# A change to a kernel

A Trainium2 kernel in raw Bass. Each change is traced through the code before it is run; then its result is given, and at the end why.

## The inputs

The reference program's inputs, by name, type and shape:

~~~text
L0_attn_a_x: float32 [16, 256, 128]
L0_attn_a_Wq: float32 [128, 128]
L0_attn_a_bq: float32 [128]
L0_attn_a_Wk: float32 [128, 128]
L0_attn_a_bk: float32 [128]
L0_attn_a_Wv: float32 [128, 128]
L0_attn_a_bv: float32 [128]
L0_attn_a_Wo: float32 [128, 128]
L0_attn_a_bo: float32 [128]
L0_attn_a_rw: float32 [16, 8, 64]
L0_attn_b_Wq: float32 [128, 128]
L0_attn_b_bq: float32 [128]
L0_attn_b_Wk: float32 [128, 128]
L0_attn_b_bk: float32 [128]
L0_attn_b_Wv: float32 [128, 128]
L0_attn_b_bv: float32 [128]
L0_attn_b_Wo: float32 [128, 128]
L0_attn_b_bo: float32 [128]
L0_ffn_wqkv: float32 [2, 128, 1536]
L0_ffn_q_scale: float32 [2, 64]
L0_ffn_k_scale: float32 [2, 64]
L0_ffn_wo: float32 [2, 512, 128]
L0_ffn_ln_g: float32 [2, 128]
L0_ffn_ln_b: float32 [2, 128]
L0_ffn_w1: float32 [2, 128, 682]
L0_ffn_b1: float32 [2, 682]
L0_ffn_w2: float32 [2, 341, 128]
L0_ffn_b2: float32 [2, 128]
~~~

## The kernel

This version passes the check below. Parts that the changes do not touch are left out, as marked.

~~~python
from contextlib import ExitStack, contextmanager
import numpy as np
import concourse.bass as bass
from concourse import mybir
F32 = mybir.dt.float32
F32R = mybir.dt.float32r
BF16 = mybir.dt.bfloat16
ACT = mybir.ActivationFunctionType
ALU = mybir.AluOpType
AX = mybir.AxisListType
P = 128
SEQS, SEQ, DIM = 16, 256, 128
TOK = SEQS * SEQ
PAIR = 2 * SEQ
PAIRS = TOK // PAIR
DEPTH = 2
HEADS, DH, WINDOW = 8, 64, 64
INNER = HEADS * DH
# ... lines 19 to 26 left out
def rotary_tables():
# ... lines 28 to 32 left out
    scale = base[None] ** ((t - SEQ // 2) / (WINDOW // 2))[:, None]
    two = lambda a: np.concatenate([a, a], 1)
    cos, sin, scale = two(np.cos(ang)), two(np.sin(ang)), two(scale)
    sign = np.where(np.arange(DH) < DH // 2, -1.0, 1.0)[None]
    qk_scale = 8.0
    tabs = np.stack([cos * scale * qk_scale, sign * sin * scale * qk_scale, cos / scale, sign * sin / scale], 1)
# ... lines 39 to 56 left out
def load_block(nc, K):
    with nc.Block() as block:
        @block.sync
        def _(sp):
            sp.dma_start(K.ident[:], K.d["c_ident"]).then_inc(K.s.const_in, 16)
            sp.dma_start(K.tok[:], K.d["L0_attn_a_x"].rearrange("b (u p) c -> p (b u) c", p=P)).then_inc(K.s.x_in, 16)
            sp.dma_start(K.rsum[:, 0, 0, 0:2 * P], K.d["c_mask"]).then_inc(K.s.const_in, 16)
            sp.dma_start(K.mean_w[:], K.d["c_mean"]).then_inc(K.s.const_in, 16)
            sp.dma_start(K.cent_w[:], K.d["c_cent"]).then_inc(K.s.const_in, 16)
            sp.wait_ge(K.s.const_in, 16 * 4)
        @block.gpsimd
        def _(pool):
            pool.memset(K.eps[:], EPS_LN)
            pool.memset(K.ssb[:], SS_BIAS)
            pool.memset(K.mhalf[:], -0.5)
            pool.memset(K.rsb[:], float(20.0 * np.log(2.0)))
        @block.tensor
        def _(pe):
            pe.wait_ge(K.s.const_in, 16 * 4)
            pe.wait_ge(K.s.x_in, 16)
            for j in range(PAIRS):
                if j >= 2:
                    pe.wait_ge(K.s.xt_out, j - 1)
                for q in range(4):
                    mm = pe.transpose(K.proj[j % 2][:, q * P:(q + 1) * P], K.tok[:, 4 * j + q, :], K.ident[:])
                mm.then_inc(K.s.xt_done, 1)
        @block.vector
        def _(dve):
            dve.wait_ge(K.s.const_in, 16 * 4)
            dve.tensor_copy(K.mask[:], K.rsum[:, 0, 0, 0:2 * P])
            dve.tensor_copy(K.identb[:], K.ident[:])
            for j in range(PAIRS):
                dve.wait_ge(K.s.xt_done, j + 1)
                dve.tensor_copy(K.X[:, j * PAIR:(j + 1) * PAIR], K.proj[j % 2][:]).then_inc(K.s.xt_out, 1)
def store_block(nc, K):
    with nc.Block() as block:
        @block.vector
        def _(dve):
            for j in range(PAIRS):
                sl = slice(j * PAIR, (j + 1) * PAIR)
                dve.tensor_tensor(K.X[:, sl], K.X[:, sl], K.Y[:, sl], ALU.add).then_inc(K.s.fin_sum, 1)
            for j in range(PAIRS):
                dve.wait_ge(K.s.fin_t, j + 1)
                dve.tensor_copy(K.tok[:, 4 * j:4 * j + 4, :], K.proj[j % 2][:].rearrange("p (q c) -> p q c", c=P)).then_inc(K.s.fin_out, 1)
        @block.tensor
        def _(pe):
            for j in range(PAIRS):
                pe.wait_ge(K.s.fin_sum, j + 1)
                if j >= 2:
                    pe.wait_ge(K.s.fin_out, j - 1)
                for q in range(4):
                    t0 = j * PAIR + q * P
                    mm = pe.transpose(K.proj[j % 2][:, q * P:(q + 1) * P], K.X[:, t0:t0 + P], K.ident[:])
                mm.then_inc(K.s.fin_t, 1)
        @block.sync
        def _(sp):
            out = K.out.rearrange("b (u p) c -> p (b u) c", p=P)
            for j in range(PAIRS):
# ... lines 115 to 138 stand in the diff
                if add_y:
                    pe.wait_ge(S.ln_add, p + 1)
                if p >= 4:
                    pe.wait_ge(S.ln_nrm, PAIRS * n + p - 3)
                pe.matmul(cent[p % 4][:], K.cent_w[:], K.X[:, pair(p)], start=True, stop=True).then_inc(S.ln_cent, 1)
            def variance(p):
                pe.wait_ge(S.ln_sq, PAIRS * n + p + 1)
                if p >= 2:
                    pe.wait_ge(S.ln_log, PAIRS * n + p - 1)
                pe.matmul(var[p % 2][:], K.mean_w[:], K.lnq[:, p % 2], start=True, stop=True).then_inc(S.ln_var, 1)
            centre(0)
            centre(1)
            for p in range(PAIRS):
                if p + 2 < PAIRS:
                    centre(p + 2)
                variance(p)
        @block.scalar
        def _(act):
            act.preload_act_table_set("natural_log_exp_and_others")
            def square(p):
                act.wait_ge(S.ln_cent, PAIRS * n + p + 1)
                if p >= 2:
                    act.wait_ge(S.ln_var, PAIRS * n + p - 1)
                act.activation(K.lnq[:, p % 2], cent[p % 4][:], ACT.Square).then_inc(S.ln_sq, 1)
            def inverse_root(p):
                act.wait_ge(S.ln_var, PAIRS * n + p + 1)
                act.activation(K.lnl[:, p % 2], var[p % 2][:], ACT.Ln, bias=K.eps[:]).then_inc(S.ln_log, 1)
                act.wait_ge(S.ln_log, PAIRS * n + p + 1)
                if p >= 2:
                    act.wait_ge(S.ln_nrm, PAIRS * n + p - 1)
                act.activation(K.lnr[:, p % 2], K.lnl[:, p % 2], ACT.Exp, scale=-0.5).then_inc(S.ln_rstd, 1)
            square(0)
            for p in range(PAIRS):
                if p + 1 < PAIRS:
                    square(p + 1)
                inverse_root(p)
        @block.vector
        def _(dve):
            for p in range(PAIRS):
                m = K.split_n * PAIRS + p
                dve.wait_ge(S.ln_rstd, PAIRS * n + p + 1)
                if split and p >= 2:
                    dve.wait_ge(S.ln_lo, m - 1)
                out = K.lnf[:, p % 2] if split else K.Y[:, pair(p)]
                dve.tensor_tensor(out, cent[p % 4][:], K.lnr[:, p % 2], ALU.mult).then_inc(S.ln_nrm, 1)
                if split:
                    dve.wait_ge(S.ln_nrm, PAIRS * n + p + 1)
# ... lines 186 to 213 stand in the diff
    sp.dma_start(K.stage1[:], d["L0_ffn_w1"][l]).then_inc(S.wm_in, 16)
    sp.dma_start(K.w2[:, 0:2, :], d["L0_ffn_w2"][l, 0:2 * P].rearrange("(c p) n -> p c n", p=P)).then_inc(S.wm_in, 16)
    sp.dma_start(K.w2[0:HID - 2 * P, 2, :], d["L0_ffn_w2"][l, 2 * P:HID]).then_inc(S.wm_in, 16)
# ... lines 217 to 222 left out
def split_mlp_weights(pool, K, n):
    S = K.s
# ... lines 225 to 227 left out
    pool.tensor_tensor(K.w1_lo, K.stage1[:], K.w1_hi.bitcast(F32), ALU.subtract)
TILES = 4 * PAIRS
LEAD = 5
FIRST, LAST = -LEAD - 1, TILES + 2
tokens = lambda t: slice(t * P, (t + 1) * P)
# ... lines 233 to 237 left out
def load_shifted(sp, K, n, q):
    S, b = K.s, q % 2
    src = K.Y[:, q * PAIR:(q + 1) * PAIR]
    if q >= 2:
        sp.wait_ge(S.f_lo, PAIRS * n + q - 1)
    sp.dma_start(K.hs[0:64, b], src[0:64]).then_inc((S.f_h0, S.f_h1)[b], 16)
    sp.dma_start(K.hs[64:128, b].rearrange("p (s t) -> p s t", s=2)[:, :, 1:SEQ],
                 src[64:128].rearrange("p (s t) -> p s t", s=2)[:, :, 0:SEQ - 1]).then_inc((S.f_h0, S.f_h1)[b], 16)
def split_product(pe, K, bank, q, t, w):
    b = q % 2
    pe.matmul(bank, K.hhi[:, b, tokens(t)], K.wqkv_hi[:, w], start=True, stop=False)
    pe.matmul(bank, K.hhi[:, b, tokens(t)], K.wqkv_lo[:, w], start=False, stop=False)
    return pe.matmul(bank, K.hlo[:, b, tokens(t)], K.wqkv_hi[:, w], start=False, stop=True)
def query_key(pe, K, n, j, banks):
    S = K.s
# ... lines 253 to 260 left out
    S = K.s
# ... lines 262 to 265 left out
def times_cos(dve, K, n, j, w, banks):
    S, t, r = K.s, j % 4, j % 2
# ... lines 268 to 270 left out
    return dve.tensor_tensor(heads(K.m1[:, r, w]), heads(banks[w][:]),
                             K.tab[:, t % 2, 2 * w].unsqueeze(1).broadcast_to([P, HEADS, DH]), ALU.mult)
def times_sin(dve, K, n, j, w, banks):
    S, t, r = K.s, j % 4, j % 2
# ... lines 275 to 277 left out
    return dve.tensor_tensor(halves(K.m2[:, r, w]), halves(banks[w][:])[:, :, ::-1],
                             K.tab[:, t % 2, 2 * w + 1].rearrange("p (a d) -> p a d", a=2).unsqueeze(1).broadcast_to(
                                 [P, HEADS, 2, DH // 2]), ALU.mult)
def norms(dve, K, n, j):
    S = K.s
    dve.wait_ge(S.f_sq, 2 * TILES * n + 2 * j + 2)
    dve.tensor_reduce(K.ss16[:], K.sq.rearrange("p w (h d) -> p (w h) d", d=DH), AX.X, ALU.add).then_inc(S.f_ss, 1)
# ... lines 285 to 289 left out
    S = K.s
# ... lines 291 to 295 left out
def high_parts(dve, K, n, q):
    S = K.s
    dve.wait_ge((S.f_h0, S.f_h1)[q % 2], 16 * PAIRS * n + 32 * (q // 2 + 1))
    if q >= 2:
        dve.wait_ge(S.f_v, TILES * n + 4 * (q - 1))
    dve.tensor_copy(K.hhi[:, q % 2], K.hs[:, q % 2]).then_inc(S.f_hi, 1)
def squares(act, K, n, j, banks):
    S = K.s
    for w in range(2):
# ... lines 305 to 307 left out
        act.activation(K.sq[:, w], banks[w][:], ACT.Square).then_inc(S.f_sq, 1)
def keep_values(act, K, n, m, bank):
    S = K.s
# ... lines 311 to 316 left out
    S = K.s
# ... lines 318 to 323 left out
    S, r = K.s, j % 2
# ... lines 325 to 329 left out
def scale(pool, K, n, j):
    S, r = K.s, j % 2
    for w in (1, 0):
        pool.wait_ge(S.f_sum, 2 * TILES * n + 2 * j + w + 1)
        pool.wait_ge(S.f_rn, TILES * n + j + 1)
        pool.tensor_tensor(heads(K.sm[:, r, w]), heads(K.sm[:, r, w]),
                           K.rnt[:, r, w * HEADS:(w + 1) * HEADS].unsqueeze(2).broadcast_to([P, HEADS, DH]),
                           ALU.mult).then_inc(S.f_scl, 1)
def low_parts(pool, K, n, q):
    S = K.s
    pool.wait_ge(S.f_hi, PAIRS * n + q + 1)
    pool.tensor_tensor(K.hlo[:, q % 2], K.hs[:, q % 2], K.hhi[:, q % 2].bitcast(F32), ALU.subtract).then_inc(S.f_lo, 1)
def attention_block(nc, K, n):
# ... lines 343 to 348 stand in the diff
            def middle_values(q):
                b = q % 2
                for s in range(2):
                    sp.wait_ge(S.f_ve, TILES * n + 4 * q + 2 * s + 2)
# ... lines 353 to 360 stand in the diff
                    load_shifted(sp, K, n, q + 2)
# ... lines 362 to 368 stand in the diff
                    pe.wait_ge(S.f_ve, TILES * n + m)
                split_product(pe, K, K.ob[:], m // 4, m % 4, 2).then_inc(S.f_v, 1)
            def scores(i):
                p, c = divmod(i, 4)
                b = p % 2
                if c == 0:
                    pe.wait_ge(S.f_tq, TILES * n + 4 * (p + 1))
                    pe.wait_ge(S.f_tk, TILES * n + 4 * (p + 1))
                for e in range(2):
                    if i >= 1:
                        pe.wait_ge(S.f_ex, 2 * TILES * n + 2 * (i - 1) + e + 1)
                    pe.matmul(K.sc[e][:].rearrange("p (s k) -> p s k", s=2), K.identb[:],
                              K.mask[:].unsqueeze(1).broadcast_to([P, 2, 2 * P]), start=True, stop=False)
                for s in range(2):
                    for w in (1, 0, 3, 2):
                        first = s * SEQ + max(0, w - 1) * WINDOW
                        keys = slice(first, s * SEQ + (w + 1) * WINDOW)
                        rows = slice(s * SEQ + w * WINDOW, s * SEQ + (w + 1) * WINDOW)
                        at = s * SEQ + w // 2 * P
                        for e in range(2):
                            r = slice(e * DH, (e + 1) * DH)
                            mm = pe.matmul(K.sc[e][w % 2 * 64:w % 2 * 64 + 64, at:at + keys.stop - keys.start],
# ... lines 391 to 400 left out
            def attend(i):
# ... lines 402 to 410 left out
                for s in range(2):
                    for k, (q0, q1) in enumerate(((0, P), (P, P + 64), (P + 64, SEQ))):
                        for e in range(2):
                            hc = slice((2 * c + e) * DH, (2 * c + e + 1) * DH)
                            blk = 2 * s + min(k, 1)
                            q = slice(0, P) if k == 0 else slice((k - 1) * 64, k * 64)
                            mm = pe.matmul(K.ob[e * DH:(e + 1) * DH, s * SEQ + q0:s * SEQ + q1],
                                           K.v[:, b, 3 * s + k, hc], K.ptb[:, r, e, blk, q], start=True, stop=True)
# ... lines 419 to 425 left out
            def project(i):
                p, c = divmod(i, 4)
                pe.wait_ge(S.f_ot, TILES * n + i + 1)
# ... lines 429 to 434 stand in the diff
                if 0 <= i < TILES:
                    scores(i)
                if 0 <= i + 3 < TILES:
# ... lines 438 to 442 left out
                if 0 <= i + LEAD - 1 < TILES:
                    turn_tile(i, i + LEAD - 1, 1)
                if 1 <= i <= TILES:
# ... lines 446 to 451 stand in the diff
                for e in range(2):
                    dve.wait_ge(S.f_sc, 2 * TILES * n + 2 * i + e + 1)
                    dve.tensor_reduce(K.nmax[:, e], blocks(K.sc[e][:]), AX.X, ALU.max, negate=True).then_inc(S.f_mx, 1)
            def keep_probabilities(i):
                dve.wait_ge(S.f_pt, 2 * TILES * n + 2 * i + 1)
                if i >= 2:
                    dve.wait_ge(S.f_pv, TILES * n + i - 1)
                dve.tensor_copy(K.ptb[:, i % 2, 0], blocks(pt[0][:])).then_inc(S.f_p0, 1)
# ... lines 460 to 469 stand in the diff
                    times_sin(dve, K, n, j, 0, K.proj)
                if 0 <= i < TILES:
# ... lines 472 to 480 left out
                    inverses(i)
                if 0 <= j - 1 < TILES:
# ... lines 483 to 490 stand in the diff
        def _(act):
            act.preload_act_table_set("natural_log_exp_and_others")
            def exponentials(i):
                r = i % 2
                for e in range(2):
# ... lines 496 to 498 left out
                    for k in range(4):
                        ins = act.activation(K.prob[:, r, e, k], K.sc[e][:, tokens(k)], ACT.Exp,
                                             bias=K.nmax[:, e, k:k + 1], accum_out=K.den[:, r, e, k:k + 1])
                    ins.then_inc(S.f_ex, 1)
            def keep_probabilities(i):
# ... lines 504 to 506 left out
                act.copy(K.ptb[:, i % 2, 1], blocks(pt[1][:])).then_inc(S.f_p1, 1)
            def keep_output(i):
# ... lines 509 to 511 left out
                act.copy(K.ot[:, i % 4], K.ob[:]).then_inc(S.f_ot, 1)
            def inverse_norms(j):
                act.wait_ge(S.f_cl, TILES * n + j + 1)
                act.activation(K.lss[:], K.ssc[:], ACT.Ln, scale=SS_SCALE, bias=K.ssb[:]).then_inc(S.f_ln, 1)
                act.wait_ge(S.f_ln, logarithms(n, j))
# ... lines 517 to 526 stand in the diff
                    keep_probabilities(i - 1)
                if 0 <= i < TILES:
                    exponentials(i)
# ... lines 530 to 536 left out
        def _(pool):
            def normalise(i):
                r = i % 2
                for e in range(2):
# ... lines 541 to 546 stand in the diff
                    normalise(i - 1)
                if 0 <= j - 1 < TILES:
                    scale(pool, K, n, j - 1)
                if i % 4 == 1 and 1 <= i and i // 4 + 2 < PAIRS:
# ... lines 551 to 558 stand in the diff
def mlp_block(nc, K, n):
    S = K.s
    NM = len(HID_CHUNKS)
    UPS = NM * PAIRS
    cent = (K.pt[0], K.pt[1], K.sc[0], K.sc[1])
    var = (K.ss, K.ob)
    pair = lambda p: slice(p * PAIR, (p + 1) * PAIR)
    with nc.Block() as block:
        @block.sync
        def _(sp):
            for k, (p0, p1) in enumerate(SHIFTS):
                c0, c1 = p0 * PAIR, p1 * PAIR
                sp.dma_start(K.shifted[0:64, c0:c1], K.Y[0:64, c0:c1]).then_inc(S.g_h[k], 16)
                sp.dma_start(K.shifted[64:128, c0:c1].rearrange("p (s t) -> p s t", t=SEQ)[:, :, 1:SEQ],
                             K.Y[64:128, c0:c1].rearrange("p (s t) -> p s t", t=SEQ)[:, :, 0:SEQ - 1]).then_inc(S.g_h[k], 16)
            if (n + 1) % DEPTH:
                load_attention_weights(sp, K, n + 1)
                for q in range(2):
                    sp.wait_ge(S.ff_y, PAIRS * n + q + 1)
                    load_shifted(sp, K, n + 1, q)
        @block.gpsimd
        def _(pool):
# ... lines 581 to 588 stand in the diff
                    sums(pool, K, n + 1, j)
                    pool.wait_ge(S.f_cl, TILES * (n + 1) + j + 1)
                    pool.tensor_tensor(K.rnt[:, j % 2], K.ssc[:], K.mhalf[:].broadcast_to([P, 2 * HEADS]), ALU.pow).then_inc(S.f_rn, 1)
                    if j < LEAD - 1:
                        scale(pool, K, n + 1, j)
        @block.tensor
        def _(pe):
            def centre(p):
                for k, (p0, p1) in enumerate(SHIFTS):
                    if p == p0:
                        pe.wait_ge(S.g_h[k], 32 * n + 32)
                if p == 0:
                    pe.wait_ge(S.g_z, n + 1)
                if p >= 4:
                    pe.wait_ge(S.g_t, PAIRS * n + p - 3)
                pe.matmul(cent[p % 4][:], K.cent_w[:], K.shifted[:, pair(p)], start=True, stop=True).then_inc(S.g_ct, 1)
            def variance(p):
                pe.wait_ge(S.g_sq, PAIRS * n + p + 1)
                if p >= 2:
                    pe.wait_ge(S.g_ln, PAIRS * n + p - 1)
                pe.matmul(var[p % 2][:], K.mean_w[:], K.lnq[:, p % 2], start=True, stop=True).then_inc(S.g_var, 1)
            def up(x):
# ... lines 611 to 615 left out
                for side in (1, 0):
                    bank = (K.proj if side else K.sc)[x % 2]
# ... lines 618 to 635 left out
            centre(0)
            centre(1)
            for p in range(PAIRS):
                if p + 2 < PAIRS:
                    centre(p + 2)
                variance(p)
            def early(x):
# ... lines 643 to 652 stand in the diff
                    if s == 2:
                        pe.wait_ge(S.f_ve, TILES * (n + 1) + 3)
                    else:
                        pe.wait_ge(S.f_tq, TILES * (n + 1) + s - 2)
                    transposes(pe, K, n + 1, s - 2, 1, K.ss)
                if 2 <= s < LEAD + 1 and r == 2:
                    pe.wait_ge(S.f_tk, TILES * (n + 1) + s - 1)
                    transposes(pe, K, n + 1, s - 2, 0, K.ss)
            for x in range(UPS):
# ... lines 662 to 664 left out
                if (n + 1) % DEPTH:
                    early(x)
            down(UPS - 1)
            if (n + 1) % DEPTH:
                early(UPS)
        @block.scalar
        def _(act):
            act.preload_act_table_set("natural_log_exp_and_others")
            def square(p):
                act.wait_ge(S.g_ct, PAIRS * n + p + 1)
                if p >= 2:
                    act.wait_ge(S.g_var, PAIRS * n + p - 1)
                act.activation(K.lnq[:, p % 2], cent[p % 4][:], ACT.Square).then_inc(S.g_sq, 1)
            def inverse_root(p):
                act.wait_ge(S.g_var, PAIRS * n + p + 1)
                act.activation(K.lnl[:, p % 2], var[p % 2][:], ACT.Ln, bias=K.eps[:]).then_inc(S.g_ln, 1)
                act.wait_ge(S.g_ln, PAIRS * n + p + 1)
                if p >= 2:
                    act.wait_ge(S.g_t, PAIRS * n + p - 1)
                act.activation(K.lnr[:, p % 2], K.lnl[:, p % 2], ACT.Exp, scale=-0.5).then_inc(S.g_rs, 1)
            def gelu(x):
# ... lines 686 to 690 left out
                act.activation(K.gl[0:hn, x % 2], K.proj[x % 2][0:hn, :], ACT.Gelu,
                               bias=K.colb[0:hn, 2 * m + 1:2 * m + 2]).then_inc(S.gl, 1)
            square(0)
            for p in range(PAIRS):
                if p + 1 < PAIRS:
                    square(p + 1)
                inverse_root(p)
            act.preload_act_table_set("gelu_and_others")
            for x in range(UPS + 1):
                if x < UPS:
                    gelu(x)
                if (n + 1) % DEPTH:
# ... lines 703 to 705 left out
                    if x in (11, 12, 13):
                        keep_values(act, K, n + 1, x - 11, K.ss)
                    if r == 2 and 2 <= s < LEAD + 1:
                        keep_queries(act, K, n + 1, s - 2, K.ss)
        @block.vector
        def _(dve):
            def normal(p):
                dve.wait_ge(S.g_rs, PAIRS * n + p + 1)
                dve.scalar_tensor_tensor(K.normed[:, pair(p)], cent[p % 4][:], K.colp[:, 0:1], K.lnr[:, p % 2],
                                         ALU.mult, ALU.mult).then_inc(S.g_t, 1)
            def split(p):
# ... lines 717 to 720 left out
                dve.tensor_scalar(K.ghi[:, b], K.normed[:, pair(p)], K.colp[:, 1:2], None, ALU.add).then_inc(S.g_hi, 1)
                dve.wait_ge(S.g_hi, PAIRS * n + p + 1)
                dve.scalar_tensor_tensor(K.glo[:, b], K.normed[:, pair(p)], K.colp[:, 1:2], K.ghi[:, b].bitcast(F32),
                                         ALU.add, ALU.subtract).then_inc(S.g_lo, 1)
            def gate(x):
# ... lines 726 to 731 left out
                dve.scalar_tensor_tensor(K.u[0:hn, x % 2], K.sc[x % 2][0:hn, :], K.colb[0:hn, 2 * m:2 * m + 1],
                                         K.gl[0:hn, x % 2], ALU.add, ALU.mult).then_inc(S.u, 1)
            def residual(p):
                dve.wait_ge(S.dn, UPS * n + NM * (p + 1))
                dve.scalar_tensor_tensor(K.Y[:, pair(p)], K.ob[:], K.colp[:, 2:3], K.Y[:, pair(p)], ALU.add, ALU.add).then_inc(S.ff_y, 1)
# ... lines 737 to 770 left out
def linear_attention_block(nc, K, A):
    S = K.s
# ... lines 773 to 775 left out
    with nc.Block() as block:
        @block.gpsimd
        def _(pool):
            pool.memset(A.bd[:], 0.0).then_inc(S.a_zero, 1)
            pool.memset(A.k2[:], 0.0)
            pool.memset(A.v[:], 1.0)
            pool.memset(A.eps[:], A_EPS)
        @block.sync
        def _(sp):
            for k, name in enumerate(("Wq", "Wk", "Wv", "Wo")):
                sp.dma_start(A.w[:, k], d["L0_attn_a_" + name]).then_inc(S.a_in, 16)
            for k, name in enumerate(("bq", "bk", "bo")):
                sp.dma_start(A.b[:, k:k + 1], d["L0_attn_a_" + name].rearrange("(p o) -> p o", o=1)).then_inc(S.a_in, 16)
            sp.dma_start(A.bv[:], d["L0_attn_a_bv"].partition_broadcast(P)).then_inc(S.a_in, 16)
            sp.dma_start(A.hm[:], d["c_hm"]).then_inc(S.a_in, 16)
            sp.wait_ge(S.a_zero, 1)
            for h in range(A_HEADS):
                sp.dma_start(A.bd[h * A_DK:(h + 1) * A_DK, h % 4 * A_F:(h % 4 + 1) * A_F], d["L0_attn_a_rw"][h]).then_inc(S.a_in, 16)
        @block.vector
        def _(dve):
            dve.wait_ge(S.a_in, 16 * (9 + A_HEADS))
            dve.tensor_copy(A.w_hi[:], A.w[:, 0:3]).then_inc(S.a_whi, 1)
            dve.wait_ge(S.a_whi, 1)
            dve.tensor_tensor(A.w_lo[:], A.w[:, 0:3], A.w_hi[:].bitcast(F32), ALU.subtract)
    with nc.Block() as block:
        @block.tensor
        def _(pe):
# ... lines 803 to 907 left out
        def _(act):
            act.preload_act_table_set("natural_log_exp_and_others")
            def keep(g, w):
# ... lines 911 to 913 left out
                act.activation((A.q, A.k)[w][:, g % 2], proj[:], ACT.Identity, bias=A.b[:, w:w + 1]).then_inc(S.a_qk, 1)
# ... lines 915 to 923 left out
            def inverse(g):
                act.wait_ge(S.a_o, 2 * g + 2)
                act.activation(A.lnd[:], den[:], ACT.Ln, bias=A.eps[:]).then_inc(S.a_ln, 1)
# ... lines 927 to 929 left out
                act.activation(A.rd[:], A.lnd[:], ACT.Exp, scale=-1.0).then_inc(S.a_rd, 1)
# ... lines 931 to 948 left out
        def _(pool):
            for g in range(PAIRS):
                for x in range(4):
                    a, jp = divmod(x, 2)
                    for kk in range(2):
                        j = 2 * jp + kk
                        part = A.kp[:, 2 * a:2 * a + 2, j * 256:(j + 1) * 256]
                        pool.wait_ge(S.a_kr, 8 * g + 2 * x + kk + 1)
                        pool.tensor_tensor(part, part, A.eps[:].unsqueeze(2).broadcast_to([P, 2, 256]), ALU.add).then_inc(S.a_ke, 1)
        @block.vector
        def _(dve):
# ... lines 960 to 986 left out
            def divide(g):
# ... lines 988 to 990 left out
                dve.tensor_tensor(A.on[:], num[:], A.rd[:], ALU.mult).then_inc(S.a_on, 1)
            def residual(g):
                sl = slice(g * PAIR, (g + 1) * PAIR)
                dve.wait_ge(S.a_w, g + 1)
                dve.scalar_tensor_tensor(K.X[:, sl], num[:], A.b[:, 2:3], K.X[:, sl], ALU.add, ALU.add).then_inc(S.a_x, 1)
# ... lines 996 to 1027 left out
def column_attention_block(nc, K, B):
    S = K.s
# ... lines 1030 to 1033 left out
    with nc.Block() as block:
        @block.gpsimd
        def _(pool):
            pool.memset(B.rd[:], 0.0)
            pool.memset(B.ks[:].bitcast(F32), 0.0)
        @block.sync
        def _(sp):
            for k, name in enumerate(("Wq", "Wk", "Wv", "Wo")):
                sp.dma_start(B.w[:, k], d["L0_attn_b_" + name]).then_inc(S.b_in, 16)
            for k, name in enumerate(("bq", "bk")):
                for x in range(B_DH):
                    sp.dma_start(B.b[x * B_G:(x + 1) * B_G, k:k + 1],
                                 d["L0_attn_b_" + name].rearrange("(g x o) -> x g o", x=B_DH, o=1)[x], allow_slow_non_contiguous=True).then_inc(S.b_in, 16)
            for k, name in enumerate(("bv", "bo")):
                sp.dma_start(B.b[:, 2 + k:3 + k], d["L0_attn_b_" + name].rearrange("(p o) -> p o", o=1)).then_inc(S.b_in, 16)
            sp.dma_start(B.sel[:], d["c_sel"]).then_inc(S.b_in, 16)
            sp.dma_start(B.dm[:], d["c_dm"]).then_inc(S.b_in, 16)
        @block.vector
        def _(dve):
            dve.wait_ge(S.b_in, 16 * 24)
            by_x = lambda w: w.rearrange("p j (x g) -> p j x g", g=B_G)
            by_g = lambda w: w.rearrange("p j (g x) -> p j x g", x=B_DH)
            dve.tensor_copy(by_x(B.w_hi[:, 0:2]), by_g(B.w[:, 0:2])).then_inc(S.b_whi, 1)
            dve.tensor_copy(B.w_hi[:, 2], B.w[:, 2]).then_inc(S.b_whi, 1)
            dve.tensor_scalar(B.bs[:], B.b[:, 0:2], B_SCALE, None, ALU.mult)
            dve.wait_ge(S.b_whi, 2)
            dve.tensor_tensor(by_x(B.w_lo[:, 0:2]), by_g(B.w[:, 0:2]), by_x(B.w_hi[:, 0:2].bitcast(F32)), ALU.subtract)
            dve.tensor_tensor(B.w_lo[:, 2], B.w[:, 2], B.w_hi[:, 2].bitcast(F32), ALU.subtract)
    bank = lambda g, j: score_banks[j] if g == 0 else K.ob
    with nc.Block() as block:
        @block.sync
        def _(sp):
# ... lines 1066 to 1093 left out
        def _(pool):
            def parts(g):
                for j in range(2):
# ... lines 1097 to 1101 left out
                    pool.tensor_tensor(B.lo[:, j], B.full[:, j], B.hi[:, j].bitcast(F32), ALU.subtract).then_inc(S.b_lo, 1)
# ... lines 1103 to 1119 left out
        def _(pe):
# ... lines 1121 to 1193 left out
        def _(dve):
            def keep(g, j):
                dve.wait_ge(S.b_proj, 3 * g + j + 1)
                if j == 2:
                    dve.tensor_scalar(K.Y[:, g * PAIR:(g + 1) * PAIR], bank(g, j)[:], B.b[:, 2:3], None, ALU.add).then_inc(S.b_full, 1)
# ... lines 1199 to 1201 left out
                dve.tensor_scalar(B.full[:, j], bank(g, j)[:], B_SCALE, B.bs[:, j:j + 1], ALU.mult, ALU.add).then_inc(S.b_full, 1)
            def maxima(q, G, h):
                for n, c in enumerate(B_HALVES[h]):
                    dve.wait_ge(S.b_sc, 16 * q + 4 * G + 2 * h + n + 1)
                    dve.tensor_reduce(B.nm[:, 4 * (G % 2) + c], score_banks[c][:].rearrange("p (b a) -> p b a", b=2),
                                      AX.X, ALU.max, negate=True).then_inc(S.b_mx, 1)
# ... lines 1208 to 1218 left out
            def widen(q):
# ... lines 1220 to 1222 left out
                for ah in range(2):
                    src = K.pt[0][:, ah * P:(ah + 1) * P].rearrange("p (c k) -> p c k", k=32)[:, :, 0:4]
                    ins = dve.tensor_tensor(B.z[:, ah].rearrange("p (c k t) -> p c k t", c=4, k=4),
                                            src.unsqueeze(3).broadcast_to([P, 4, 4, B_T]),
                                            B.dm[:].unsqueeze(1).unsqueeze(1).broadcast_to([P, 4, 4, B_T]), ALU.mult)
                ins.then_inc(S.b_z, 1)
            def weigh(q):
# ... lines 1230 to 1233 left out
                dve.tensor_tensor(B.o[:], K.pt[0][:, SEQ:2 * SEQ], K.Y[:, q * SEQ:(q + 1) * SEQ], ALU.mult).then_inc(S.b_o, 1)
            def residual(q):
                sl = slice(q * SEQ, (q + 1) * SEQ)
                dve.wait_ge(S.b_wo, q + 1)
                dve.scalar_tensor_tensor(K.X[:, sl], K.pt[0][:, 0:SEQ], B.b[:, 3:4], K.X[:, sl], ALU.add, ALU.add).then_inc(S.b_x, 1)
# ... lines 1239 to 1263 left out
        def _(act):
            act.preload_act_table_set("exp_and_others")
            for q in range(SEQS):
                for G in range(4):
                    for h in range(2):
                        for n, c in enumerate(B_HALVES[h]):
# ... lines 1270 to 1273 left out
                            for bt in range(2):
                                act.activation(B.E[:, slot, bt], score_banks[c][:, bt * SEQ:(bt + 1) * SEQ], ACT.Exp,
                                               bias=B.nm[:, slot, bt:bt + 1], accum_out=B.dn[:, slot, bt:bt + 1]).then_inc(S.b_ex, 1)
class Semaphores:
    def __init__(self, new):
# ... lines 1279 to 1286 left out
        self.ln_cent = new("ln_cent")
        self.ln_sq = new("ln_sq")
        self.ln_var = new("ln_var")
        self.ln_log = new("ln_log")
        self.ln_rstd = new("ln_rstd")
        self.ln_nrm = new("ln_nrm")
        self.ln_hi = new("ln_hi")
# ... lines 1294 to 1303 stand in the diff
        self.f_lo = new("f_lo")
        self.f_q = new("f_q")
        self.f_sq = new("f_sq")
# ... lines 1307 to 1394 left out
def ffn(nc, K, rep):
    with ExitStack() as ctx:
        def sb(name, shape, dt=F32):
            return ctx.enter_context(nc.sbuf_tensor(f"ffn{rep}_" + name, shape, dt))
        K.wqkv_hi = sb("wqkv_hi", [P, 3, INNER], F32R)
        K.wqkv_lo = sb("wqkv_lo", [P, 3, INNER], F32R)
        K.w1_hi = sb("w1_hi", [P, 6 * P], F32R)[:, 0:2 * HID]
        K.w1_lo = sb("w1_lo", [P, 6 * P], F32R)[:, 0:2 * HID]
        K.wo = sb("wo", [P, CHUNKS, P])
        K.w2 = sb("w2", [P, 3, P])
        K.colb = sb("colb", [P, 6])
        K.cols = sb("cols", [P, 4, DH])
        K.tab = sb("tab", [P, 2, 4, DH])
        K.hhi = sb("hhi", [P, 2, PAIR], F32R)
        K.hlo = sb("hlo", [P, 2, PAIR], F32R)
        K.v = sb("v", [P, 2, 6, INNER])
        K.ss16 = sb("ss16", [P, 2 * HEADS])
        K.ssc = sb("ssc", [P, 2 * HEADS])
        K.lss = sb("lss", [P, 2 * HEADS])
        K.rnt = sb("rnt", [P, 2, 2 * HEADS])
        K.nmax = sb("nmax", [P, 2, 4])
        K.den = sb("den", [P, 2, 2, 4])
        K.rden = sb("rden", [P, 2, 2, 4])
        K.prob = sb("prob", [P, 2, 2, 4, P])
        K.ptb = sb("ptb", [P, 2, 2, 4, P])
        K.ot = sb("ot", [P, CHUNKS, PAIR])
        K.m1, K.m2, K.sm = K.pa, K.pb, K.rsum
        K.sq, K.hs = K.rn[:, 0], K.rn[:, 1]
        K.qT = sb("qT", [P, 2, CHUNKS, PAIR])
        K.kT = sb("kT", [P, 2, CHUNKS, PAIR])
        K.normed, K.shifted = (x[:].rearrange("p b c t -> p (b c t)") for x in (K.qT, K.kT))
        K.stage = K.v[:].rearrange("p a b c -> p (a b c)")
        K.rot = K.stage[:, 3 * INNER:4 * INNER].rearrange("p (a b d) -> p a b d", a=2, b=4)
# ... lines 1428 to 1436 stand in the diff
def linear_attention(nc, K):
    with ExitStack() as ctx:
        def sb(name, shape, dt=F32):
            return ctx.enter_context(nc.sbuf_tensor("linear_" + name, shape, dt))
        A = Bag()
        A.w = sb("w", [P, 4, P])
        A.b = sb("b", [P, 3])
        A.eps = sb("eps", [P, 1])
# ... lines 1445 to 1449 left out
        A.q = sb("q", [P, 2, PAIR])
        A.k = sb("k", [P, 2, PAIR])
        A.v = sb("v", [P, 2, 4, A_M, 32])
        A.kp = sb("kp", [P, 4, A_HEADS * A_F])
        A.qp = sb("qp", [P, 2, A_M, PAIR])
        A.kvs = sb("kvs", [P, PAIR])
        A.k2 = sb("k2", [P, 2, 2, A_M, 32])
        A.lnd = sb("lnd", [P, PAIR])
        A.rd = sb("rd", [P, PAIR])
        A.on = sb("on", [P, PAIR])
        linear_attention_block(nc, K, A)
def column_attention(nc, K):
    with ExitStack() as ctx:
# ... lines 1463 to 1470 left out
        B.full = sb("full", [P, 2, PAIR])
        B.hi = sb("hi", [P, 2, PAIR], F32R)
        B.lo = sb("lo", [P, 2, PAIR], F32R)
# ... lines 1474 to 1488 left out
def split_parts(nc, K, stage):
    with nc.sbuf_tensor(stage + "_HI", [P, TOK], F32R) as K.HI, nc.sbuf_tensor(stage + "_LO", [P, TOK], F32R) as K.LO:
        yield
def build(nc, d, out):
    with ExitStack() as ctx:
        K = Bag()
        K.d, K.out = d, out
        K.s = Semaphores(lambda name: ctx.enter_context(nc.semaphore(name)))
# ... lines 1497 to 1500 left out
        K.X = sb("X", [P, TOK])
        K.Y = sb("Y", [P, TOK])
        K.tok = K.Y[:].rearrange("p (j c) -> p j c", c=P)
        K.ident = sb("ident", [P, P])
        K.identb = sb("identb", [P, P], BF16)
        K.mask = sb("mask", [P, 2 * P], BF16)
        K.mean_w = sb("mean_w", [P, P])
        K.cent_w = sb("cent_w", [P, P])
        K.eps = sb("eps", [P, 1])
        K.ssb = sb("ssb", [P, 1])
        K.mhalf = sb("mhalf", [P, 1])
        K.rsb = sb("rsb", [P, 1])
        K.colp = sb("colp", [P, 3])
        K.rn = sb("rn", [P, 2, 2, PAIR])
        K.pa = sb("pa", [P, 2, 2, PAIR])
        K.pb = sb("pb", [P, 2, 2, PAIR])
        K.rsum = sb("rsum", [P, 2, 2, PAIR])
        K.lnq, K.lnl, K.lnr, K.lnf = K.pb[:, 0], K.pb[:, 1], K.rsum[:, 0], K.rsum[:, 1]
        K.proj = [ps("proj0"), ps("proj1")]
        K.sc = [ps("sc0"), ps("sc1")]
        K.pt = [ps("pt0"), ps("pt1")]
        K.ss, K.ob = ps("ss"), ps("ob")
# ... lines 1523 to 1545 left out
~~~

## The check

Each version is built for the chip and then run in the instruction-level simulator with its race detector on. The run must end, and the outputs must be finite and agree with the reference within bounds. A version can fail by a data race, a semaphore race, a deadlock, NaN or inf, wrong values, a read of memory that it has not written, or a refusal by the build. The simulator fills memory that was never written with NaN and refuses most reads of bytes that still belong to an earlier tile. The race detector takes semaphore waits and drains, with what follows from them, as order. Queue order serves between TensorE's matmuls and transposes, except in the row-tile case below; on another engine it does not order a compute instruction's write after an earlier compute instruction's read, whatever the distance. It also counts as data races, when nothing orders them, two engines on one PSUM bank and 32-partition quadrant, reads included; two matmuls from different row tiles of one tiling mode into one bank and quadrant; and two Pool instructions in which different Q7 cores both read or both write the same 16 partitions, the cores being counted from each operand's start partition. A wait on an engine's compute instruction covers its earlier compute instructions. Most reads of SBUF or PSUM bytes last written under another tensor's name are refused, padding included.

## Change 1, to the kernel above

~~~diff
--- before.py
+++ after.py
@@ -115,24 +115,17 @@
                 sp.wait_ge(K.s.fin_out, j + 1)
                 sp.dma_start(out[:, 4 * j:4 * j + 4, :], K.tok[:, 4 * j:4 * j + 4, :]).then_inc(K.s.stored, 16)
             sp.wait_ge(K.s.stored, 16 * PAIRS)
-def norm_block(nc, K, n, add_y=False, split=False, layer=None):
+def norm_block(nc, K, n, add_y=False, split=False):
     S = K.s
     cent = (K.pt[0], K.pt[1], K.sc[0], K.sc[1])
     var = (K.ss, K.ob)
     pair = lambda p: slice(p * PAIR, (p + 1) * PAIR)
     with nc.Block() as block:
-        if layer is not None:
-            @block.sync
-            def _(sp):
-                load_attention_weights(sp, K, layer)
         @block.gpsimd
         def _(pool):
             if add_y:
                 for p in range(PAIRS):
                     pool.tensor_tensor(K.X[:, pair(p)], K.X[:, pair(p)], K.Y[:, pair(p)], ALU.add).then_inc(S.ln_add, 1)
-            if layer is not None:
-                pool.memset(K.hs, 0.0)
-                split_attention_weights(pool, K, layer)
         @block.tensor
         def _(pe):
             def centre(p):
@@ -186,28 +179,39 @@
                     dve.tensor_copy(K.HI[:, pair(p)], out).then_inc(S.ln_hi, 1)
                     dve.wait_ge(S.ln_hi, m + 1)
                     dve.tensor_tensor(K.LO[:, pair(p)], out, K.HI[:, pair(p)].bitcast(F32), ALU.subtract).then_inc(S.ln_lo, 1)
-ATT_LOADS = 16 * 9
+ATT_LOADS = 16 * 8
 MLP_LOADS = 16 * 12
 def load_attention_weights(sp, K, n):
     S, d, l = K.s, K.d, n % DEPTH
-    sp.dma_start(K.stage[:, 0:3 * INNER], d["L0_ffn_wqkv"][l]).then_inc(S.wa_in, 16)
+    part = lambda k: slice(k * INNER, (k + 1) * INNER)
+    for k in range(2):
+        sp.dma_start(K.stage[:, part(k)], d["L0_ffn_wqkv"][l, :, part(k)]).then_inc(S.wa_w[k], 16)
     sp.dma_start(K.rot, d["c_rot"]).then_inc(S.wa_in, 16)
-    sp.dma_start(K.wo[:], d["L0_ffn_wo"][l].rearrange("(c p) n -> p c n", p=P)).then_inc(S.wa_in, 16)
     for k, name in enumerate(("L0_ffn_q_scale", "L0_ffn_k_scale")):
         sp.dma_start(K.cols[:, 2 * k], d[name][l].partition_broadcast(P)).then_inc(S.wa_in, 16)
         for h in range(2):
             sp.dma_start(K.cols[:, 2 * k + 1, h * 32:(h + 1) * 32],
                          d[name][l, (1 - h) * 32:(2 - h) * 32].partition_broadcast(P)).then_inc(S.wa_in, 16)
-def split_attention_weights(pool, K, n):
+    sp.dma_start(K.stage[:, part(2)], d["L0_ffn_wqkv"][l, :, part(2)]).then_inc(S.wa_w[2], 16)
+    sp.dma_start(K.wo[:], d["L0_ffn_wo"][l].rearrange("(c p) n -> p c n", p=P)).then_inc(S.wa_in, 16)
+def split_query_key_weights(pool, K, n):
     S = K.s
     part = lambda k: K.stage[:, k * INNER:(k + 1) * INNER]
+    for k in range(2):
+        pool.wait_ge(S.wa_w[k], 16 * (n + 1))
+        pool.tensor_copy(K.wqkv_hi[:, k], part(k)).then_inc(S.wa_hi, 1)
     pool.wait_ge(S.wa_in, ATT_LOADS * (n + 1))
-    for k in range(3):
-        pool.tensor_copy(K.wqkv_hi[:, k], part(k)).then_inc(S.wa_hi, 1)
     pool.tensor_tensor(K.tab[:], K.rot, K.cols[:].unsqueeze(1).broadcast_to([P, 2, 4, DH]), ALU.mult)
-    for k in range(3):
+    for k in range(2):
         pool.wait_ge(S.wa_hi, 3 * n + k + 1)
         pool.tensor_tensor(K.wqkv_lo[:, k], part(k), K.wqkv_hi[:, k].bitcast(F32), ALU.subtract).then_inc(S.wa_lo, 1)
+def split_value_weights(pool, K, n):
+    S = K.s
+    part = K.stage[:, 2 * INNER:3 * INNER]
+    pool.wait_ge(S.wa_w[2], 16 * (n + 1))
+    pool.tensor_copy(K.wqkv_hi[:, 2], part).then_inc(S.wa_hi, 1)
+    pool.wait_ge(S.wa_hi, 3 * n + 3)
+    pool.tensor_tensor(K.wqkv_lo[:, 2], part, K.wqkv_hi[:, 2].bitcast(F32), ALU.subtract).then_inc(S.wa_lo, 1)
 def load_mlp_weights(sp, K, n):
     S, d, l = K.s, K.d, n % DEPTH
     column = lambda x: x.rearrange("(p o) -> p o", o=1)
@@ -343,6 +347,10 @@
     S = K.s
     pt = K.pt
     begin = 0 if n % DEPTH else FIRST
+    entry = PAIRS * (n + 1)
+    pair = lambda p: slice(p * PAIR, (p + 1) * PAIR)
+    ahead = 5
+    due = lambda i, k: ahead + i - FIRST - 1 - k if 0 < i - FIRST - k <= PAIRS - ahead else None
     with nc.Block() as block:
         @block.sync
         def _(sp):
@@ -353,8 +361,11 @@
                     sp.dma_start(K.v[0:64, b, 3 * s + 1], K.v[64:128, b, 3 * s]).then_inc((S.f_vm0, S.f_vm1)[b], 16)
                     sp.dma_start(K.v[64:128, b, 3 * s + 1], K.v[0:64, b, 3 * s + 2]).then_inc((S.f_vm0, S.f_vm1)[b], 16)
             if begin < 0:
-                load_shifted(sp, K, n, 0)
-                load_shifted(sp, K, n, 1)
+                load_attention_weights(sp, K, n)
+                sp.wait_ge(S.f_z, n // DEPTH + 1)
+                for q in range(2):
+                    sp.wait_ge(S.ln_nrm, entry + q + 1)
+                    load_shifted(sp, K, n, q)
             load_mlp_weights(sp, K, n)
             for q in range(PAIRS):
                 if q + 2 < PAIRS:
@@ -362,7 +373,18 @@
                 middle_values(q)
         @block.tensor
         def _(pe):
+            def centre(p):
+                if p >= 2:
+                    pe.wait_ge(S.ln_nrm, entry + p - 1)
+                pe.matmul(K.sc[p % 2][:], K.cent_w[:], K.X[:, pair(p)], start=True, stop=True).then_inc(S.ln_cent, 1)
+            def variance(p):
+                pe.wait_ge(S.ln_sq, entry + p + 1)
+                if p >= 1:
+                    pe.wait_ge(S.ln_log, entry + p)
+                pe.matmul(K.ss[:], K.mean_w[:], K.nq[:, p % 2], start=True, stop=True).then_inc(S.ln_var, 1)
             def values(m, i):
+                if m == 0 and begin < 0:
+                    pe.wait_ge(S.wa_lo, 3 * (n + 1))
                 if i >= 2:
                     pe.wait_ge(S.f_ot, TILES * n + i - 1)
                 elif m >= 1:
@@ -429,6 +451,14 @@
                 if c == 0 and p >= 1:
                     pe.wait_ge(S.f_y, PAIRS * n + p)
                 pe.matmul(K.ss[:], K.wo[:, c], K.ot[:, c], start=(c == 0), stop=(c == CHUNKS - 1)).then_inc(S.f_wo, 1)
+            if begin < 0:
+                centre(0)
+                centre(1)
+                for p in range(ahead):
+                    variance(p)
+                    if p + 2 < ahead:
+                        centre(p + 2)
+                pe.wait_ge(S.wa_lo, 3 * n + 2)
             for i in range(begin, LAST):
                 if 0 <= i + LEAD < TILES:
                     query_key(pe, K, n, i + LEAD, K.proj)
@@ -446,6 +476,10 @@
                     attend(i - 1)
                 if 0 <= i + LEAD - 1 < TILES:
                     turn_tile(i, i + LEAD - 1, 0)
+                if i < 0 and due(i, 1) is not None:
+                    variance(due(i, 1))
+                if i < 0 and due(i, 0) is not None:
+                    centre(due(i, 0))
         @block.vector
         def _(dve):
             def maxima(i):
@@ -460,10 +494,18 @@
             def inverses(i):
                 dve.wait_ge(S.f_ex, 2 * TILES * n + 2 * i + 2)
                 dve.reciprocal(K.rden[:, i % 2], K.den[:, i % 2]).then_inc(S.f_rd, 1)
+            def normal(p):
+                dve.wait_ge(S.ln_rstd, entry + p + 1)
+                dve.tensor_tensor(K.Y[:, pair(p)], K.sc[p % 2][:], K.nr[:, p % 2], ALU.mult).then_inc(S.ln_nrm, 1)
             def residual(p):
                 sl = slice(p * PAIR, (p + 1) * PAIR)
                 dve.wait_ge(S.f_wo, TILES * n + 4 * (p + 1))
                 dve.tensor_tensor(K.Y[:, sl], K.ss[:], K.Y[:, sl], ALU.add).then_inc(S.f_y, 1)
+            if begin < 0:
+                for p in range(ahead):
+                    normal(p)
+                    if p in (2, 4):
+                        high_parts(dve, K, n, p // 2 - 1)
             for i in range(begin, LAST):
                 j = i + LEAD
                 if 0 <= j < TILES:
@@ -483,8 +525,8 @@
                     keep_keys(dve, K, n, j - 1, pt[1])
                 if i % 4 == 1 and i >= 5:
                     residual((i - 5) // 4)
-                if i in (FIRST, FIRST + 2):
-                    high_parts(dve, K, n, (i - FIRST) // 2)
+                if i < 0 and due(i, 2) is not None:
+                    normal(due(i, 2))
                 if i % 4 == 0 and 0 <= i and i // 4 + 2 < PAIRS:
                     high_parts(dve, K, n, i // 4 + 2)
         @block.scalar
@@ -517,10 +559,32 @@
                 if j >= 2:
                     act.wait_ge(S.f_scl, 2 * TILES * n + 2 * (j - 1))
                 act.activation(K.rnt[:, j % 2], K.lss[:], ACT.Exp, scale=-0.5, bias=K.rsb[:]).then_inc(S.f_rn, 1)
+            def square(p):
+                act.wait_ge(S.ln_cent, entry + p + 1)
+                if p >= 2:
+                    act.wait_ge(S.ln_var, entry + p - 1)
+                act.activation(K.nq[:, p % 2], K.sc[p % 2][:], ACT.Square).then_inc(S.ln_sq, 1)
+            def inverse_root(p):
+                act.wait_ge(S.ln_var, entry + p + 1)
+                act.activation(K.nl[:, p % 2], K.ss[:], ACT.Ln, bias=K.eps[:]).then_inc(S.ln_log, 1)
+                act.wait_ge(S.ln_log, entry + p + 1)
+                if p >= 2:
+                    act.wait_ge(S.ln_nrm, entry + p - 1)
+                act.activation(K.nr[:, p % 2], K.nl[:, p % 2], ACT.Exp, scale=-0.5).then_inc(S.ln_rstd, 1)
+            if begin < 0:
+                square(0)
+                for p in range(ahead):
+                    if p + 1 < ahead:
+                        square(p + 1)
+                    inverse_root(p)
             for i in range(begin, LAST):
                 j = i + LEAD
                 if 0 <= j < TILES:
                     squares(act, K, n, j, K.proj)
+                if i < 0 and due(i, 2) is not None:
+                    inverse_root(due(i, 2))
+                if i < 0 and due(i, 1) is not None:
+                    square(due(i, 1))
                 if 0 <= i + 3 < TILES:
                     keep_values(act, K, n, i + 3, K.ob)
                 if 1 <= i <= TILES:
@@ -541,6 +605,13 @@
                     pool.wait_ge(S.f_rd, TILES * n + i + 1)
                     pool.tensor_tensor(K.prob[:, r, e], K.prob[:, r, e], K.rden[:, r, e].unsqueeze(2).broadcast_to([P, 4, P]),
                                        ALU.mult).then_inc(S.f_pn, 1)
+            if begin < 0:
+                pool.memset(K.hs, 0.0).then_inc(S.f_z, 1)
+                pool.wait_ge(S.f_z, n // DEPTH + 1)
+                split_query_key_weights(pool, K, n)
+                low_parts(pool, K, n, 0)
+                split_value_weights(pool, K, n)
+                low_parts(pool, K, n, 1)
             for i in range(begin, LAST):
                 j = i + LEAD
                 if 1 <= i <= TILES:
@@ -551,8 +622,6 @@
                     low_parts(pool, K, n, i // 4 + 2)
                 if 0 <= j < TILES:
                     sums(pool, K, n, j)
-                if i in (FIRST, FIRST + 2):
-                    low_parts(pool, K, n, (i - FIRST) // 2)
                 if i == TILES - LEAD:
                     split_mlp_weights(pool, K, n)
 SHIFTS = ((0, 1), (1, 2), (2, 4), (4, 6), (6, 8))
@@ -581,8 +650,9 @@
             pool.memset(K.shifted[64:128].rearrange("p (s t) -> p s t", t=SEQ)[:, :, 0:1], 0.0).then_inc(S.g_z, 1)
             if (n + 1) % DEPTH:
                 pool.wait_ge(S.g_z, n + 1)
-                split_attention_weights(pool, K, n + 1)
+                split_query_key_weights(pool, K, n + 1)
                 low_parts(pool, K, n + 1, 0)
+                split_value_weights(pool, K, n + 1)
                 for j in range(LEAD):
                     if j == 2:
                         low_parts(pool, K, n + 1, 1)
@@ -643,10 +713,12 @@
                 s, r = divmod(x - 7, 3)
                 if r == 0 and 0 <= s < LEAD:
                     if s == 0:
-                        pe.wait_ge(S.wa_lo, 3 * (n + 2))
+                        pe.wait_ge(S.wa_lo, 3 * (n + 1) + 2)
                     query_key(pe, K, n + 1, s, K.pt)
                 if x in (11, 12, 13):
-                    if x > 11:
+                    if x == 11:
+                        pe.wait_ge(S.wa_lo, 3 * (n + 2))
+                    else:
                         pe.wait_ge(S.f_ve, TILES * (n + 1) + x - 11)
                     split_product(pe, K, K.ss[:], 0, x - 11, 2).then_inc(S.f_v, 1)
                 if 2 <= s < LEAD + 1 and r == 1:
@@ -1294,10 +1366,12 @@
         self.ln_lo = new("ln_lo")
         self.ln_add = new("ln_add")
         self.wa_in = new("wa_in")
+        self.wa_w = [new(f"wa_w{k}") for k in range(3)]
         self.wa_hi = new("wa_hi")
         self.wa_lo = new("wa_lo")
         self.wm_in = new("wm_in")
         self.wm_hi = new("wm_hi")
+        self.f_z = new("f_z")
         self.f_h0 = new("f_h0")
         self.f_h1 = new("f_h1")
         self.f_hi = new("f_hi")
@@ -1428,9 +1502,10 @@
         K.stage1 = sb("stage1", [P, 2 * HID])
         K.ghi = sb("ghi", [P, 2, PAIR], F32R)
         K.glo = sb("glo", [P, 2, PAIR], F32R)
+        K.nq, K.nl = (K.ptb[:, r].rearrange("p e k j -> p e (k j)") for r in range(2))
+        K.nr = K.ot[:, 0:2]
         K.gl, K.u = (x[:, 0].rearrange("p e k j -> p e (k j)") for x in (K.prob, K.ptb))
         n = rep * DEPTH
-        norm_block(nc, K, 2 * rep + 1, layer=n)
         for l in range(DEPTH):
             attention_block(nc, K, n + l)
             mlp_block(nc, K, n + l)
~~~

### Trace

**Step 1. The hunks in order.**
- `norm_block` loses `layer`, and with it the weight load, `memset(K.hs)` and weight split.
- `ATT_LOADS` goes from 16·9 to 16·8. The weight DMAs now use `wa_w[0..2]`, and the split becomes query/key and value functions.
- `attention_block` gains `entry`, `ahead = 5` and `due`.
- SP loads weights, then waits `f_z` and `ln_nrm` before `load_shifted` 0 and 1.
- PE gains `centre` (banks `sc[p%2]`) and `variance` (bank `ss`), plus a `wa_lo` wait in `values` and before the loop.
- DVE gains `normal`, and `high_parts` 0 and 1 move.
- ACT gains `square` and `inverse_root` on `nq`, `nl`, `nr`.
- Pool does the memset, splits and low parts before its loop.
- The MLP block changes its `wa_lo` thresholds and split order.
- There are four new semaphores. `nq`, `nl` alias `ptb`, and `nr` aliases `ot[:, 0:2]`.
- `ffn` drops its `norm_block` call.

**Step 2. Weight counts.** On `wa_in`: rot 1, wo 1, and cols 2·(1+2)=6, so 8 DMAs, matching 16·8. Each `wa_w[k]` gets 16 per layer against `16 * (n + 1)`. `wa_hi` gets 2+1 per layer; its waits 3n+1, 3n+2, 3n+3 fit. `wa_lo` reaches 3n+2 after query/key and 3n+3 after value. For the MLP block, layer n+1 gives 3(n+1)+2 and 3(n+2), as written.

**Step 3. Can values overwrite the stage?** `K.stage` is `K.v`: parts 0..2 are `v[:,0,0..2]` and rot is `v[:,0,3]`. The first product, m=0, waits `S.wa_lo, 3 * (n + 1)`. That is the last Pool subtract, and it covers the earlier `tab` product. `keep_values` consumes that product, so the overwrite follows. In the MLP block x == 11 waits `3 * (n + 2)`. Closed.

**Step 4. Norm counters.** The removed call had n = 2·rep+1. `entry = PAIRS * (n + 1)` with n = 2·rep gives the same base. Eight increments per semaphore are needed. The `due` tables with FIRST = -6 are:
- `due(i,0)`: i=-5,-4,-3 give 5,6,7.
- `due(i,1)`: i=-4,-3,-2 give 5,6,7.
- `due(i,2)`: i=-3,-2,-1 give 5,6,7.

With 0..4 in the prologue, that makes eight each.

**Step 5. Norm handshake.** `centre(2)` waits `ln_nrm` entry+1, which is normal(0), itself behind square(0) through `ln_rstd`. `centre(7)` waits entry+6, which is normal(5) at DVE i=-3. Normal(5) needs inverse_root(5) at ACT i=-3, which needs variance(5) at PE i=-4. No cycle shows. `variance(p)` into the single bank `ss` waits `ln_log` entry+p, the Ln of p-1. Square(p) rewrites `nq[p%2]` after `ln_var` entry+p-1.

The write of `nl[p%2]` after the Exp(p-2) read is on ACT, where queue order is not enough. Ln(p) waits variance(p), which waits square(p), issued after Exp(p-2). At p=7, square(7) is at i=-2 after inverse_root(6), which covers Exp(5). `nr[p%2]` is rewritten after `ln_nrm` entry+p-1. Closed.

**Step 6. Do the later shifted loads read finished Y?** SP waits `ln_nrm` for pairs 0 and 1 only. `load_shifted(2)` waits `f_lo` 8n+1. That low part needs `f_hi` from high_parts(0), issued after normal(2), so pair 2 is covered. Load 3 needs high_parts(1), issued after normal(4). Load 4 needs high_parts(2) at i=0, after normal(7) at i=-1. All covered. The zero column of `hs` is ordered by SP's `f_z` wait.

**Step 7. Prologue progress.** DVE runs normal 0,1,2 and then waits `f_h0`. SP needs only `f_z` and `ln_nrm` 1 for that. Pool does the query/key split, low 0, value split, low 1. PE waits `wa_lo` 3n+2 after variance(4). Nothing waits in a ring.

**Step 8. Aliases.** `ptb[:,0]` and `ptb[:,1]` are written by ACT before PE and ACT read them. `ot[:,0:2]` is written by Exp before `normal` reads it. The tensor names are the same, so no foreign bytes are read. The real `ptb` and `ot` writers come at i≥1 or behind scores, maxima and exponentials. Those chains pass DVE instructions of i=0, issued after normal(7). Operands are fp32 with one PSUM input in `normal`, which is legal.

**Step 9. Who takes `sc` after the norm?** `scores(0)` first writes `K.sc[e]` with the mask matmul. Its guard `if i >= 1: pe.wait_ge(S.f_ex, ...)` does not apply at i=0. The last norm user of `sc[0]` is normal(6) at DVE i=-2. For `sc[1]` it is normal(7) at DVE i=-1. Does any wait put scores(0) after normal(7)?

Direct waits: PE waits `ln_nrm` at most at entry+6, in centre(7). ACT's inverse_root(7) also asks entry+6. SP asks entry+2. Nothing asks for entry+8.

Through `f_tk` ≥ TILES·n+4: the fourth increment is keep_keys(3). DVE calls `keep_keys(dve, K, n, j - 1, pt[1])` with j = i+5, so tile 3 is at i=-1. In the body it stands before `if i < 0 and due(i, 2) is not None: normal(due(i, 2))`. So the wait covers normal(6) but not normal(7), which is issued after it.

Through `f_tq` ≥ 4: tile 3's queries must be kept before exponentials(0), or scores(0) could never start. On ACT nothing before that needs DVE work from i=0. Inverse_root(7) feeds normal(7) and does not follow it.

**Step 10. Other routes to that order.** Between PE's i=-1 tail and scores(0) stands only `query_key(pe, K, n, 5, K.proj)`. Its waits are left out. The reuse it has to guard is of the proj banks, read for tile 4 by ACT squares and by DVE `times_cos`/`times_sin` early in i=-1, again before normal(7). DVE work for tile 5 comes after query_key(5), so it cannot be its precondition. Pool's scale of tile 3 depends on tile 3 norms, earlier still. No printed path reaches normal(7).

PE may therefore write `sc[1]` while DVE reads it for pair 7. This is a write against a read of the same bytes, and also two engines on one bank and quadrant. The Trainium skill's PSUM page says that bank sharing is not arbitrated and raises a collision. The old code had a block boundary here.

**Step 11. Remaining place: `ss`.** `project(0)` writes `ss` only after scores, exponentials and kept output. Its last norm reader, Ln(7) on ACT at i=-1, precedes those. Closed.

**Step 12. Weighing.** Counters, aliases, Y coverage and progress hold. One access is open: scores(0) into `sc[1]` against normal(7). A detector that takes only waits and drains, with what follows from them, as order between engines should report it at the first entry, before any value is compared. The residual doubt is the left-out waits of `query_key`. The forecast is a data race.

Verdict before the run: it fails with a data race (chance of passing: 10 in 100).

### Result

The version failed with a data race.

~~~text
PsumBankConflict: PSUM bank conflict (core 0): PE WRITE(sc1) and the earlier DVE READ(sc1) both use PSUM bank 3, partitions 0-31, and nothing orders them: the earlier instruction is DVE instruction #192 and engine PE is only synchronized with DVE instructions through #191.
Prior Instruction I-4819 : DVE TensorTensor wait:S[ln_rstd]>=16 out=[dt.float32@Y_set+3584:[[4096, 128], [1, 512]]] in=[dt.float32@sc1_set:[[512, 128], [1, 512]], dt.float32@ffn0_ot_set+512:[[2048, 128], [1, 512]]] op=AluOpType.mult  update:S[ln_nrm]++1
Current Instruction I-2450 :  PE Matmult out=[dt.float32@sc1_set:[[512, 128], [1, 512]]] in=[dt.bfloat16@mask_set:[[256, 128], [0, 2], [1, 256]], dt.bfloat16@identb_set:[[128, 128], [1, 128]]] start_tensor_calc=True stop_tensor_calc=False tile_size=(128, 128) tile_position=(0, 0) 
~~~

## Trying a fix

Steps 9 and 10 found it: DVE #192 is `normal(7)` (`Y_set+3584` is 7·512, `ln_rstd` ≥ 16), reading `sc1`. PE, the mask matmul of `scores(0)`, is synchronized only through #191. It needs `ln_nrm` at `entry + PAIRS`, which also frees `sc0`.

~~~diff
--- before.py
+++ after.py
@@ -397,4 +397,6 @@
                     pe.wait_ge(S.f_tq, TILES * n + 4 * (p + 1))
                     pe.wait_ge(S.f_tk, TILES * n + 4 * (p + 1))
+                if i == 0 and begin < 0:
+                    pe.wait_ge(S.ln_nrm, entry + PAIRS)
                 for e in range(2):
                     if i >= 1:
~~~

The eighth increment comes from `normal(7)` itself, so both `sc` banks are free before `scores(0)`. `normal(7)` needs `inverse_root(7)` and `variance(7)`, issued by PE at i=-2, so the wait should close no cycle. The next increment belongs to a later block, so the count is safe. What remains is a second fault, perhaps in a left-out guard, that this first report hid. Chance of passing: 85 in 100.

The patched version passed the check.

The pass confirms that a PE wait on the eighth `ln_nrm` increment orders `scores(0)` after `normal(7)` and closes no ring; the patched version was not run on a chip. It cures the fault and keeps the merged norm. It gives up one overlap: the `sc[0]` mask matmul now waits for `normal(7)` too, although `f_tk` already placed it after `normal(6)`.

## Why change 1 failed

The check's rule decides: PE and DVE on one PSUM bank and quadrant must be ordered by a wait or a drain, or by what follows from them, reads included. Before the change the norm ran in its own `norm_block`, and the end of that block separated its `sc` reads from `scores(0)`.

The Trainium skill's PSUM page says that hardware does not arbitrate, raises `PSUM_COLLISION`, and mostly gives a colliding reader wrong data. A chip is therefore exposed when the two overlap.

The trace in hindsight. The forecast was right, and by the true cause. Steps 9 and 10 decided it, and they hold. Step 10 left one doubt, the left-out waits of `query_key`. The result settles it, since none of them carried PE past the instruction before the racing read. The alias and counter steps are consistent with the patched version, which passed with only the added wait.

To carry over. When a stage is merged into a block whose loop reuses its PSUM banks, check the first-trip write that skips its steady-state guard. Find a wait or a drain that covers the stage's last access to that bank, read or write, not just the instruction issued before it.
